# A change to a kernel

A Trainium2 kernel in raw Bass. Each change is traced through the code before it is run; then its result is given, and at the end why.

## The inputs

The reference program's inputs, by name, type and shape:

~~~text
L0_attn_x: float32 [2, 512, 256]
L0_attn_Wq: float32 [2048, 256]
L0_attn_Wk: float32 [2048, 256]
L0_attn_Wv: float32 [2048, 256]
L0_attn_Wo: float32 [256, 2048]
L0_ffn_router_w: float32 [32, 256]
L0_ffn_gate_w: float32 [32, 96, 256]
L0_ffn_up_w: float32 [32, 96, 256]
L0_ffn_down_w: float32 [32, 256, 96]
L1_attn_w_norm: float32 [256]
L1_attn_W_in: float32 [256, 1024]
L1_attn_conv_w: float32 [4, 512]
L1_attn_conv_b: float32 [512]
L1_attn_W_xp: float32 [512, 160]
L1_attn_W_dt: float32 [128, 512]
L1_attn_b_dt: float32 [512]
L1_attn_A_log: float32 [512, 16]
L1_attn_D: float32 [512]
L1_attn_W_out: float32 [512, 256]
L1_ffn_gate_cp: float32 [2033]
L1_ffn_up_cp: float32 [2033]
L1_ffn_down_cp: float32 [2033]
L2_attn_nu_log: float32 [32]
L2_attn_theta_log: float32 [32]
L2_attn_B_re: float32 [32, 256]
L2_attn_B_im: float32 [32, 256]
L2_attn_C_re: float32 [256, 32]
L2_attn_C_im: float32 [256, 32]
L2_attn_D: float32 [256]
L2_ffn_lut: float32 [16]
L2_ffn_gate_idx: int32 [688, 256]
L2_ffn_up_idx: int32 [688, 256]
L2_ffn_down_idx: int32 [256, 688]
L3_attn_w_q: float32 [256, 2048]
L3_attn_b_q: float32 [2048]
L3_attn_w_k: float32 [256, 2048]
L3_attn_b_k: float32 [2048]
L3_attn_w_v: float32 [256, 2048]
L3_attn_b_v: float32 [2048]
L3_attn_w_o: float32 [2048, 256]
L3_attn_b_o: float32 [256]
L3_ffn_router_scale: float32 [256]
L3_ffn_gate_w: float32 [256, 8]
L3_ffn_gate_up: float32 [8, 256, 512]
L3_ffn_down: float32 [8, 256, 256]
L3_ffn_per_expert_scale: float32 [8]
~~~

## The kernel

This version passes the check below. Parts that the changes do not touch are left out, as marked.

~~~python
from contextlib import ExitStack
import numpy as np
import concourse.bass as bass
from concourse import mybir
FP32 = mybir.dt.float32
FP32R = mybir.dt.float32r
BF16 = mybir.dt.bfloat16
INT32 = mybir.dt.int32
ACT = mybir.ActivationFunctionType
ALU = mybir.AluOpType
AXIS = mybir.AxisListType
P = 128
BATCH, T, D = 2, 512, 256
# ... lines 14 to 19 stand in the diff
E3, TOP3, I3 = 8, 2, 256
GROUPS = 8
F0 = E0 * I0 // GROUPS
F3 = E3 * I3 // GROUPS
CH, NS, RANK, TAPS = 512, 16, 128, 4
# ... lines 25 to 33 left out
LUT_COLS = KD * 2 * INTER2 + 6 * D
# ... lines 35 to 38 left out
        self.sem = ctx.enter_context(nc.semaphore(name))
        self.base = 0
    def at(self, n):
        return self.base + n
    def close(self, n):
        self.base = self.base + n
class Chain:
    def __init__(self, eng, count, start=0):
        self.eng, self.count, self.start, self.n = eng, count, start, 0
    def link(self, instruction):
        instruction.then_inc(self.count.sem, 1)
        self.n += 1
    def wait(self):
        self.eng.wait_ge(self.count.sem, self.count.at(self.start + self.n))
    def all(self, instruction):
        self.link(instruction)
        self.wait()
class Machine:
    def __init__(self, nc, ctx, dram):
        self.nc, self.ctx, self.dram = nc, ctx, dram
        self.signals = {}
        sb = lambda name, shape, dt=FP32: ctx.enter_context(nc.sbuf_tensor(name, shape, dt))
# ... lines 61 to 63 left out
        self.xnT_parts = [sb(f"xnT_{part}", [P, KD, T], FP32R) for part in ("high", "low")]
# ... lines 65 to 77 left out
        self.banks = ctx.enter_context(nc.psum_tensor("banks", [P, 6, 512], FP32))
    def sig(self, name):
        if name not in self.signals:
            self.signals[name] = Signal(self.nc, self.ctx, name)
        return self.signals[name]
# ... lines 83 to 90 left out
    def __init__(self, close=lambda: None, sync=None, tensor=None, vector=None, scalar=None, gpsimd=None):
        self.close, self.sync, self.tensor, self.vector, self.scalar, self.gpsimd = (
            close, sync, tensor, vector, scalar, gpsimd)
# ... lines 94 to 122 left out
def exact_product(nc, out, left, right, start, stop, **kw):
    for n, (a, b) in enumerate(((0, 0), (0, 1), (1, 0))):
        last = nc.tensor.matmul(out, left[a], right[b], start=start and n == 0, stop=stop and n == 2, **kw)
    return last
# ... lines 127 to 132 left out
def transition(m, ctx):
    nc, dram = m.nc, m.dram
    sb = m.local(ctx)
# ... lines 136 to 149 left out
    def load(sp):
        for b in range(BATCH):
            sp.dma_start(m.x_of[b][:], dram["x"][b].rearrange("(t p) d -> p t d", p=P))\
              .then_inc(m.sig(f"x_loaded{b}").sem, 16)
        for dst, src in constants:
            sp.dma_start(dst, src).then_inc(loaded.sem, 16)
# ... lines 156 to 162 left out
        chain = Chain(act, act_chain)
# ... lines 164 to 178 left out
        chain = Chain(dve, lru_chain)
# ... lines 180 to 204 left out
        chain = Chain(dve, lru_chain)
# ... lines 206 to 224 left out
    def close():
        for s, n in ((loaded, 16 * len(constants)), (lru_act, 3), (lru_dve, 3), (zeroed, 1)):
            s.close(n)
    return (Stage(sync=load, vector=zero, tensor=wait_constants), Stage(close, vector=vector, scalar=scalar),
            Stage(vector=powers))
class SplineRows:
    def __init__(self, m, ctx):
        sb = m.local(ctx)
        self.m = m
        self.rows = sb("spline_rows", [P, 8, 3, D])
        self.loaded, self.chain = m.sig("points_loaded"), m.sig("pool_chain")
# ... lines 236 to 240 left out
    def make(self, pool, interlude):
        m, nc = self.m, self.m.nc
        load = lambda n: pool.dma_start(self.coef[:, n % 2], m.dram["spline_coef"][n])\
            .then_inc(self.coef_loaded[n % 2].sem, 16)
        pool.dma_start(self.points[:], m.dram["spline_points"]).then_inc(self.loaded.sem, 16)
# ... lines 246 to 248 left out
        chain = Chain(pool, self.chain)
        for n in range(8):
            pool.wait_ge(self.coef_loaded[n % 2].sem, self.coef_loaded[n % 2].at(16 * (n // 2 + 1)))
            rows = self.rows[:, n]
            for j in range(WINDOW):
# ... lines 254 to 257 left out
                chain.wait()
# ... lines 259 to 262 left out
            chain.wait()
# ... lines 264 to 296 left out
        def close():
            turned.close(8)
            stored.close(8)
        return Stage(close, tensor=tensor, scalar=scalar)
class TableWeights:
# ... lines 302 to 304 left out
        sb = m.local(ctx)
# ... lines 306 to 312 left out
        self.loaded, self.chain = m.sig("table_loaded"), m.sig("table_chain")
        self.idx_loaded = [m.sig(f"idx_loaded{i}") for i in range(2)]
        self.read = m.sig("chunk_read")
    def load(self, sp, g, par):
        src = self.m.dram["lut_idx"][bass.ds(g, 1)].rearrange("a p f -> (a p) f")
        sp.dma_start(self.idx[:, par], src).then_inc(self.idx_loaded[par].sem, 16)
    def start(self, sp):
        sp.dma_start(self.table[:], self.m.dram["lut"].broadcast_to([P, LUT])).then_inc(self.loaded.sem, 16)
    def first(self, dve):
        dve.wait_ge(self.loaded.sem, self.loaded.at(16))
        low, high = (self.table[:].rearrange("p (j e) -> p e j", e=2)[:, e] for e in range(2))
        self.m.nc.vector.tensor_tensor(self.delta[:], high, low, ALU.subtract).then_inc(self.loaded.sem, 1)
    def part(self, dve, g, par, pair, quarter):
        nc, chain = self.m.nc, Chain(dve, self.chain, self.LINKS * g)
        carry = lambda n: nc.vector.memset(self.carrier[:, n:n + 1], 0.0)
        done = (0, 4, 4 + self.SPLIT, 8 + self.SPLIT)[quarter]
        chain.n = done
        tree, bits = self.leaves, self.bits
        if quarter == 0:
            dve.wait_ge(self.idx_loaded[par].sem, self.idx_loaded[par].at(16 * (pair + 1)))
# ... lines 333 to 335 left out
        if quarter == 1:
            chain.wait()
# ... lines 338 to 342 left out
        if quarter == 2:
            dve.wait_ge(self.leaves_ready.sem, self.leaves_ready.at(g + 1))
            chain.wait()
# ... lines 346 to 348 left out
        if quarter == 3:
            chain.wait()
# ... lines 351 to 353 left out
            chain.wait()
            carry(2)
            chain.link(nc.vector.copy_predicated(tree[:, 0], bits[:, 3], tree[:, 4]))
            chain.wait()
# ... lines 358 to 367 left out
    def close(self):
        self.bits_ready.close(GROUPS)
        self.leaves_ready.close(GROUPS)
        self.loaded.close(17)
        self.chain.close(GROUPS * self.LINKS)
        self.read.close(GROUPS)
        for s in self.idx_loaded:
            s.close(16 * GROUPS // 2)
# ... lines 376 to 382 left out
def normalise(m, b, layer, scalar_between=None, vector_between=None):
# ... lines 384 to 387 left out
    def vector(dve):
        chain = Chain(dve, ln_chain)
        if layer == 0:
            dve.wait_ge(m.sig(f"x_loaded{b}").sem, 16)
        if layer:
# ... lines 393 to 395 left out
            chain.wait()
        for t in range(NT):
            chain.link(nc.vector.bn_stats(m.stats[:, t], x[:, t]))
        chain.wait()
        for t in range(NT):
            chain.link(nc.vector.bn_aggr(m.mv[:, t], m.stats[:, t]))
        chain.wait()
# ... lines 403 to 412 left out
        for k in range(KD):
            dve.wait_ge(high_ready.sem, high_ready.at(k + 1))
            high, low = (part[:, k] for part in m.xnT_parts)
# ... lines 416 to 435 left out
    def close():
        for s, n in ((stepped, 1), (rooted, 1), (normed, NT), (turned, KD), (high_ready, KD), (low_ready, KD)):
            s.close(n)
    return Stage(close, vector=vector, scalar=scalar, tensor=tensor)
def wait_xnT(m, eng):
    for part in (m.sig("xnT_high"), m.sig("xnT_low")):
        eng.wait_ge(part.sem, part.at(KD))
SCORE_AT = {3: (0, 0), 2: (1, 0), 1: (2, 0), 0: (2, 2 * P)}
PROB_AT = {3: 0, 2: T, 1: T + 3 * P, 0: T + 5 * P}
PROB_COLS = 10 * P
TURNED_BANKS = ((0, 4 * P), (T, 3 * P), (T + 3 * P, 3 * P))
# ... lines 447 to 455 stand in the diff
    qk_ready, qk_rest_ready, max_ready = m.sig("qk_ready"), m.sig("qk_rest_ready"), m.sig("max_ready")
    exp_ready, probs_ready, v_ready = m.sig("exp_ready"), m.sig("probs_ready"), m.sig("v_ready")
    probsT_ready, y_ready, dve_chain = m.sig("probsT_ready"), m.sig("y_ready"), m.sig("dve_chain")
    rope_loaded = m.sig("rope_loaded")
# ... lines 460 to 478 stand in the diff
    yT, yT_low = sb("yT", [P, T], FP32R), sb("yT_low", [P, T], FP32R)
    row_max, neg_max = sb("row_max", [P, NT]), sb("neg_max", [P, NT])
    row_sum, row_inv = sb("row_sum", [P, NT]), sb("row_inv", [P, NT])
    if spline:
# ... lines 483 to 488 stand in the diff
    def prob_tile(i):
        return probs[:, PROB_AT[i]:PROB_AT[i] + (i + 1) * P]
    def turned_tile(k, of=None):
# ... lines 492 to 509 stand in the diff
        else:
            sp.dma_start(biases[:], m.dram["biases3"]).then_inc(rope_loaded.sem, 16)
            sp.dma_start(one_row[:], m.dram["ones"]).then_inc(rope_loaded.sem, 16)
            for half in range(2):
                sp.dma_start(bo_row[:, half, :], m.dram["bo"]).then_inc(rope_loaded.sem, 16)
# ... lines 515 to 534 stand in the diff
                for k in range(KD):
                    at = (which * KD + k) * HD
# ... lines 537 to 552 stand in the diff
                out = score_tile(i)
                q, key = slice(i * P, (i + 1) * P), slice(0, (i + 1) * P)
                if rotary:
                    nc.tensor.matmul(out, qkT[:, 0, q], qkT[:, 1, key], start=True, stop=False)
                else:
                    exact_product(nc, out, [a[:, 0, q] for a in (qkT, qkT_low)],
# ... lines 559 to 563 left out
        def turn():
            for k in range(NT):
                out = score_tile(3 - k)
                for i in range(k, NT):
                    last = nc.tensor.transpose(out[:, (i - k) * P:(i - k + 1) * P],
                                               prob_tile(i)[:, k * P:(k + 1) * P], m.ident[:])
                if k != 2:
                    last.then_inc(turned.sem, 1)
# ... lines 572 to 593 stand in the diff
            if not first:
                pe.wait_ge(probsT_ready.sem, probsT_ready.at(3 * h))
                if not rotary:
                    pe.wait_ge(probsT_low.sem, probsT_low.at(3 * h))
            score()
            if not final:
                project(h + 1, 1 - par)
# ... lines 601 to 623 stand in the diff
            clear_acc(m, pe)
        else:
            pe.wait_ge(rope_loaded.sem, rope_loaded.at(64))
            for h in range(2):
# ... lines 628 to 645 stand in the diff
                    last = nc.vector.scalar_tensor_tensor(
# ... lines 647 to 666 stand in the diff
                if n < 3:
                    dve.wait_ge(scored.sem, scored.at(3 * h + n + 1))
                chain.link(nc.vector.reduce_max(row_max[:, i:i + 1], score_tile(i), AXIS.X))
            chain.wait()
            nc.vector.tensor_scalar(neg_max[:], row_max[:], -QK_SCALE, None, ALU.mult)\
              .then_inc(max_ready.sem, 1)
            dve.wait_ge(exp_ready.sem, exp_ready.at(h + 1))
            chain.all(nc.vector.reciprocal(row_inv[:], row_sum[:]))
            for i in (3, 2, 1, 0):
                last = nc.vector.tensor_scalar(prob_tile(i), prob_tile(i), row_inv[:, i:i + 1], None,
                                               ALU.mult)
            last.then_inc(probs_ready.sem, 1)
        def store_low(h):
            if not rotary:
                for k, (at, cols) in enumerate(TURNED_BANKS):
                    dve.wait_ge(probsT_ready.sem, probsT_ready.at(3 * h + k + 1))
                    nc.vector.tensor_tensor(probsT_lows[:, at:at + cols], m.banks[:, k, 0:cols],
                                            probsT[:, at:at + cols].bitcast(FP32), ALU.subtract)\
                      .then_inc(probsT_low.sem, 1)
            dve.wait_ge(y_ready.sem, y_ready.at(h + 1))
            if rotary:
                last = nc.vector.scalar_tensor_tensor(yT_low[:], v_psum, 1.0 / 3.0, yT[:].bitcast(FP32),
                                                      ALU.mult, ALU.subtract)
            else:
                last = nc.vector.scalar_tensor_tensor(yT_low[:], v_psum, bias_of(h, 2), yT[:].bitcast(FP32),
# ... lines 692 to 728 stand in the diff
                last = nc.scalar.activation(prob_tile(i), score_tile(i), ACT.Exp, bias=neg_max[:, i:i + 1],
# ... lines 730 to 736 left out
        def store_y(h):
            act.wait_ge(attended.sem, attended.at(h + 1))
            if rotary:
                nc.scalar.activation(yT[:], v_psum, ACT.Copy, scale=1.0 / 3.0).then_inc(y_ready.sem, 1)
            else:
# ... lines 742 to 765 stand in the diff
        if ahead:
            ahead.second_high(act)
# ... lines 768 to 782 stand in the diff
                     (attended, HEADS), (added, HEADS + 1), (qk_ready, HEADS), (max_ready, HEADS), (exp_ready, HEADS),
# ... lines 784 to 791 stand in the diff
        else:
            rope_loaded.close(64)
            qk_high.close(2 * HEADS)
            v_low.close(HEADS)
# ... lines 796 to 801 stand in the diff
    return dram[bass.ds(h, 1)].rearrange("a p f -> (a p) f")
# ... lines 803 to 808 left out
        self.multiply, self.turn, self.add, self.activate = multiply, turn, add, activate
        self.store_turned, self.store_low, self.gate, self.close = store_turned, store_low, gate, close
        self.act_out, self.hidden = act_out, hidden
def gated_mlp_engines(m, shape, sb, first_bank, gate_up, down, scale_of, split, turned_banks=2):
# ... lines 813 to 815 left out
    F, R = shape.cols, len(shape.rows)
# ... lines 817 to 851 left out
    def turn(pe, n, par):
        pe.wait_ge(hidden_ready.sem, hidden_ready.at(n + 1))
        if turned_banks == 1 and n:
            pe.wait_ge(hiddenT_ready.sem, hiddenT_ready.at(n))
            pe.wait_ge(low_ready.sem, low_ready.at(n))
        for r, rows in enumerate(shape.rows):
            last = nc.tensor.transpose(turned_psum(par)[0:rows, r], hidden[par][:, r * P:r * P + rows], m.ident[:])
        last.then_inc(hidden_turned.sem, 1)
    def add(pe, n, t, par, gpar):
        pe.wait_ge(hiddenT_ready.sem, hiddenT_ready.at(n + 1))
        if split:
            pe.wait_ge(low_ready.sem, low_ready.at(n + 1))
            for r, rows in enumerate(shape.rows):
                left = [hiddenT[par][0:rows, r], hiddenT_low[par][0:rows, r]]
                last = exact_product(nc, m.acc_tile(t), left, [part[0:rows] for part in down(gpar, r)],
                                     False, False, skip_group_check=True)
# ... lines 868 to 879 left out
        last = nc.scalar.activation(hiddenT[par][:, 0:whole], turned_psum(par)[:, 0:whole], ACT.Copy)
# ... lines 881 to 884 left out
    def store_low(dve, n, par):
        dve.wait_ge(hiddenT_ready.sem, hiddenT_ready.at(n + 1))
        whole = sum(r == P for r in shape.rows)
        for rows, r in [(P, slice(0, whole))] + [(rows, slice(whole, R)) for rows in shape.rows[whole:]]:
            last = nc.vector.tensor_tensor(hiddenT_low[par][0:rows, r], turned_psum(par)[0:rows, r],
                                           hiddenT[par][0:rows, r].bitcast(FP32), ALU.subtract)
        last.then_inc(low_ready.sem, 1)
# ... lines 892 to 903 left out
    def close():
        n = NT * shape.groups
        for s in (gate_done, gated, hidden_ready, hidden_turned, hiddenT_ready, added):
            s.close(n)
        if split:
            low_ready.close(n)
# ... lines 910 to 912 left out
        self.load, self.route, self.begin_vector, self.choose = load, route, begin_vector, choose
        self.begin_scalar, self.first_high, self.second_high = begin_scalar, first_high, second_high
def mixture(m, layer, ctx, with_table=False, merged=True):
# ... lines 916 to 918 left out
    F, R = shape.cols, len(shape.rows)
# ... lines 920 to 926 left out
    dve_chain = m.sig("route_chain")
# ... lines 928 to 930 left out
    sb = m.local(ctx)
    GU = KD * 2 * F
    raw = [sb(f"experts{i}", [P, GU + R * D]) for i in range(2)]
    parts = [[sb(f"experts_{part}{i}", [P, GU + R * D], FP32R) for part in ("high", "low")] for i in range(2)]
# ... lines 935 to 949 left out
    multiply, turn, add = mlp.multiply, mlp.turn, mlp.add
    activate, store_turned, store_low, gate = mlp.activate, mlp.store_turned, mlp.store_low, mlp.gate
# ... lines 952 to 955 left out
    def load_router(sp):
        sp.dma_start(router[:], router_dram).then_inc(loaded.sem, 16)
        if layer == 3:
            sp.dma_start(router_scale[:], m.dram["router_scale"]).then_inc(loaded.sem, 16)
            sp.dma_start(per_expert[:], m.dram["per_expert"].broadcast_to([P, E])).then_inc(loaded.sem, 16)
    def sync(sp):
        def load(g, gpar):
            sp.dma_start(raw[gpar][:], head_rows(experts_dram, g)).then_inc(experts_loaded[gpar].sem, 16)
# ... lines 964 to 990 left out
    def tensor(pe):
# ... lines 992 to 994 left out
        def step(n, c, pair):
            if c < UNROLL:
                gpar, t, nxt = c // NT, c % NT, (c + 1) % UNROLL
            if n is not None and not (isinstance(n, int) and n == ITEMS - 1):
                if nxt % NT == 0:
                    pe.wait_ge(gu_split.sem, gu_split.at(2 * pair + (3 if nxt == 0 else 2)))
                multiply(nxt % NT, nxt % 2, nxt // NT)
            turn(pe, n, c % 2)
            if not (isinstance(n, int) and n == 0):
                prev = (c - 1) % UNROLL
                if prev % NT == 0:
                    pe.wait_ge(down_split.sem, down_split.at(2 * pair + 1 + prev // NT))
                add(pe, n - 1, prev % NT, prev % 2, prev // NT)
# ... lines 1008 to 1019 left out
        chain = Chain(dve, dve_chain)
# ... lines 1021 to 1035 left out
        chain = chains[0]
# ... lines 1037 to 1058 left out
        chain = chains[0]
# ... lines 1060 to 1076 left out
        def step(n, c, pair):
            nxt, nxt_pair = (c + 1) % UNROLL, pair + (c + 1) // UNROLL
            if not (isinstance(n, int) and n == ITEMS - 1):
                gate(dve, n + 1, 2 * nxt_pair + nxt // NT, nxt % NT, nxt % 2)
            store_low(dve, n, c % 2)
            if table:
                table.part(dve, 2 * pair + c // NT, c // NT, pair, c % NT)
# ... lines 1084 to 1115 left out
        def step_act(n, c, pair, final=False):
# ... lines 1117 to 1141 left out
        def low(columns, high, split, g, gpar):
            pool.wait_ge(high.sem, high.at(g + 1))
            nc.gpsimd.tensor_tensor(parts[gpar][1][:, columns], raw[gpar][:, columns],
                                    parts[gpar][0][:, columns].bitcast(FP32), ALU.subtract)\
              .then_inc(split.sem, 1)
# ... lines 1147 to 1165 left out
    def close():
        mlp.close()
        added.close(1)
        if table:
            table.close()
        loaded.close(16 * n_loads)
        for s in (routed, logits_in, exp_in):
            s.close(1)
        if layer == 3:
            stepped.close(1)
            rooted.close(1)
            scaled_router.close(1)
            square_step.close(NT)
        for s in experts_loaded:
            s.close(16 * GROUPS // 2)
        for s in (gu_high, gu_split, down_high, down_split):
            s.close(GROUPS)
# ... lines 1183 to 1185 left out
    nc, dram = m.nc, m.dram
# ... lines 1187 to 1199 left out
    dve_chain, rms_chain = m.sig("dve_chain"), m.sig("rms_chain")
# ... lines 1201 to 1208 left out
    sb = m.local(ctx)
# ... lines 1210 to 1217 left out
    split = sb("split", [3 * 2 * NS, T], BF16)
# ... lines 1219 to 1234 left out
    multiply, turn, add = mlp.multiply, mlp.turn, mlp.add
# ... lines 1236 to 1297 left out
        for which, stored, done in ((1, c_stored, c_spread), (0, b_stored, b_spread)):
# ... lines 1299 to 1313 left out
        for step in range(STEPS):
# ... lines 1315 to 1385 left out
        for step in range(STEPS):
# ... lines 1387 to 1397 left out
        chain = Chain(dve, rms_chain)
# ... lines 1399 to 1406 left out
        chain = Chain(dve, dve_chain)
# ... lines 1408 to 1458 left out
        for step in range(STEPS):
# ... lines 1460 to 1483 left out
        for step in range(STEPS):
# ... lines 1485 to 1488 left out
    def close():
        mlp.close()
        inflow_ready.close(KC * NS)
        for s, n in ((in_weights, 16), (loaded, 16 * len(loads)), (square_step, NT), (stepped, 1), (rooted, 1),
                     (scaled, NT), (turned, KD), (xmT_ready, KD), (projected, 2 * KC), (xs_ready, KC),
                     (z_ready, KC), (conv_ready, KC), (u_ready, KC), (low_rank, 1), (dt_in, 1), (bc_split, 1),
                     (b_spread, NS), (c_spread, NS), (first_tap, KC), (padded, 1), (b_stored, NS), (c_stored, NS), (dt_done, KC), (dt_parts, KC),
                     (softplus_step, 3), (delta_ready, 1), (decay_ready, KC * NS), (scanned, KC * NS + DECAYS),
                     (product_ready, KC * NS), (summed, KC * NS + PRODUCTS), (y_taken, KC), (gated_y, KC),
                     (joined, KC)):
            s.close(n)
# ... lines 1500 to 1504 left out
def linear_recurrence(m, b, ctx):
    nc, dram = m.nc, m.dram
# ... lines 1507 to 1511 left out
    sb = m.local(ctx)
    w_b, w_c = sb("w_b", [P, KD, N2]), sb("w_c", [N2, D])
    h = sb("h", [N2, T])
    GU = KD * 2 * INTER2
    pieces = [(0, GU // 2), (GU // 2, GU), (GU, LUT_COLS)]
    parts = [sb(f"lut_{part}", [P, LUT_COLS], FP32R) for part in ("high", "low")]
# ... lines 1518 to 1525 left out
    multiply, turn, add = mlp.multiply, mlp.turn, mlp.add
    activate, store_turned, gate = mlp.activate, mlp.store_turned, mlp.gate
    store_low = mlp.store_low
    lru_psum = m.banks[0:N2, 4 + 1, :]
    def sync(sp):
        sp.dma_start(w_b[:], dram["lru_b"]).then_inc(loaded.sem, 16)
        sp.dma_start(w_c[:], dram["lru_c"]).then_inc(loaded.sem, 16)
        sp.dma_start(skip[:], dram["lru_d"].broadcast_to([P, D])).then_inc(skip_loaded.sem, 16)
# ... lines 1534 to 1582 left out
    def scalar(act):
        def high(piece):
            at = slice(*pieces[piece])
            nc.scalar.activation(parts[0][:, at], m.lut_w[:, at], ACT.Copy).then_inc(piece_high.sem, 1)
# ... lines 1587 to 1594 left out
    def gpsimd(pool):
        for n, piece in enumerate((0, 2, 1)):
            at = slice(*pieces[piece])
            pool.wait_ge(piece_high.sem, piece_high.at(n + 1))
            nc.gpsimd.tensor_tensor(parts[1][:, at], m.lut_w[:, at], parts[0][:, at].bitcast(FP32),
                                    ALU.subtract).then_inc(piece_split.sem, 1)
# ... lines 1601 to 1606 left out
    def close():
        mlp.close()
        piece_high.close(3)
        piece_split.close(3)
        loaded.close(32)
        skip_loaded.close(16)
        skip_step.close(1)
        for s, n in ((projected, 1), (h_ready, STEPS + 1), (stepped, STEPS)):
            s.close(n)
# ... lines 1616 to 1632 left out
    def close():
        joined.close(2)
        stored.close(32)
    return Stage(close, sync=sync, tensor=tensor, vector=vector), Stage(sync=last_sync)
def attention_layer(m, b, layer, ctx, before=()):
    experts, ahead = mixture(m, layer, ctx)
    first, first_scalar, heads = attention(m, layer, ctx, ahead=ahead)
    norm = normalise(m, b, layer, first_scalar)
    run(m, first, *before, norm, heads, experts)
def hybrid_stack_kernel(nc, dram, out):
    with ExitStack() as ctx:
        m = Machine(nc, ctx, dram)
        before = []
        for b in range(BATCH):
            if b == 0:
                with ExitStack() as rows_ctx:
                    spline = SplineRows(m, rows_ctx)
                    constants, decay, powers = transition(m, rows_ctx)
                    with ExitStack() as layer_ctx:
                        first, first_scalar, heads = attention(m, 0, layer_ctx, spline)
# ... lines 1653 to 1671 left out
def shape_constants():
# ... lines 1673 to 1678 left out
    cos, sin = np.cos(theta.astype(np.float64)), np.sin(theta.astype(np.float64))
# ... lines 1680 to 1688 left out
    base, frac, at = spline_grid()
# ... lines 1690 to 1705 left out
    at = i - 1 - base[:, None]
    assert at.max() + 3 < WINDOW
    return base, frac, at
def spline_rows_of():
    half, q, p = np.meshgrid(np.arange(2), np.arange(4), np.arange(P), indexing="ij")
    return (4 * (half * P + p) + q).reshape(8, P)
def by_rows(w, rows=P):
    return np.ascontiguousarray(w.reshape(-1, rows, w.shape[-1]).transpose(1, 0, 2))
def laid_out(v):
    out = {"x": v["L0_attn_x"]}
    order = np.concatenate([np.arange(0, 32), np.arange(64, 96), np.arange(32, 64), np.arange(96, 128)])
# ... lines 1717 to 1726 stand in the diff
        both = np.stack([gate, up], 1).reshape(KD, P, 2, GROUPS, -1)
        return np.ascontiguousarray(both.transpose(3, 1, 0, 2, 4).reshape(GROUPS, P, -1))
    def down(w):
        w = w.reshape(GROUPS, -1, P, D)
        return np.ascontiguousarray(w.transpose(0, 2, 1, 3).reshape(GROUPS, P, -1))
    experts = lambda gate_up, down: np.ascontiguousarray(np.concatenate([gate_up, down], 2))
# ... lines 1733 to 1767 left out
def kernel(**inputs):
# ... lines 1769 to 1774 left out
    dram = {name[3:]: nc.dram_tensor(name, a.shape, mybir.dt.from_np(a.dtype), kind="ExternalInput").ap()
# ... lines 1776 to 1780 left out
~~~

## The check

Each version is built for the chip and then run in the instruction-level simulator with its race detector on. The run must end, and the outputs must be finite and agree with the reference within bounds. A version can fail by a data race, a semaphore race, a deadlock, NaN or inf, wrong values, a read of memory that it has not written, or a refusal by the build. The simulator fills memory that was never written with NaN and refuses most reads of bytes that still belong to an earlier tile.

## Change 1, to the kernel above

~~~diff
--- before.py
+++ after.py
@@ -14,6 +14,8 @@
 NT = T // P
 KD = D // P
 HEADS, HD = 16, 128
+PAIRS = HEADS // 2
+LOOP = 4
 QK_SCALE = float(HD) ** -0.5
 MASKED = -1e30
 E0, TOP0, I0 = 32, 4, 96
@@ -447,9 +449,12 @@
 def attention(m, layer, ctx, spline=None, ahead=None):
     nc = m.nc
     rotary = layer == 0
-    heads_dram = m.dram[f"heads{layer}"]
+    heads_dram, values_dram = m.dram[f"heads{layer}"], m.dram[f"values{layer}"]
     loaded = [m.sig(f"head_loaded{i}") for i in range(2)]
-    qkv_high, qkv_split, wo_high, wo_split = m.sig("qkv_high"), m.sig("qkv_split"), m.sig("wo_high"), m.sig("wo_split")
+    values_loaded = [m.sig(f"values_loaded{i}") for i in range(2)]
+    qk_split_high, qk_split, wo_high, wo_split = (m.sig("qk_weights_high"), m.sig("qk_weights_split"),
+                                                  m.sig("wo_high"), m.sig("wo_split"))
+    values_high, values_split = m.sig("values_high"), m.sig("values_split")
     qk_high, v_low, probsT_low, y_low = m.sig("qk_high"), m.sig("v_low"), m.sig("probsT_low"), m.sig("y_low")
     qk_projected, v_projected, scored = m.sig("qk_projected"), m.sig("v_projected"), m.sig("scored")
     turned, attended, added = m.sig("turned"), m.sig("attended"), m.sig("head_added")
@@ -460,19 +465,22 @@
     CHAIN_QK = 3 if rotary else 0
     CHAIN_SOFTMAX = 5
     sb = m.local(ctx)
-    QKV = 3 * KD * HD
-    raw = [sb(f"head{i}", [P, QKV + D]) for i in range(2)]
-    parts = [[sb(f"head_{part}{i}", [P, QKV + D], FP32R) for part in ("high", "low")] for i in range(2)]
+    QK = 2 * KD * HD
+    VALUES = KD * 2 * HD
+    raw = [sb(f"head{i}", [P, QK + D]) for i in range(2)]
+    raw_values = [sb(f"values{i}", [P, VALUES]) for i in range(2)]
+    parts = [[sb(f"head_{part}{i}", [P, QK + D], FP32R) for part in ("high", "low")] for i in range(2)]
+    values_parts = [[sb(f"values_{part}{i}", [P, VALUES], FP32R) for part in ("high", "low")] for i in range(2)]
     qkT = sb("qkT", [P, 2, T], FP32 if rotary else FP32R)
-    v = [sb(f"v{i}", [P, NT, HD], FP32 if rotary else FP32R) for i in range(2)]
+    v = [sb(f"v{i}", [P, NT, 2 * HD], FP32 if rotary else FP32R) for i in range(2)]
     if not rotary:
         qkT_low = sb("qkT_low", [P, 2, T], FP32R)
-        v_lows = [sb(f"v_low{i}", [P, NT, HD], FP32R) for i in range(2)]
+        v_lows = [sb(f"v_low{i}", [P, NT, 2 * HD], FP32R) for i in range(2)]
         probsT_lows = sb("probsT_low", [P, PROB_COLS], FP32R)
         biases = sb("biases", [P, HEADS, 3])
         bo_row, one_row = sb("bo_row", [1, 2, D]), sb("one_row", [1, P])
     if rotary:
-        rot = sb("rot", [64, 2, 2, T])
+        rot = sb("rot", [64, 2, T])
         rope_cos, rope_sin = sb("rope_cos", [64, T]), sb("rope_sin", [64, T])
     probs = sb("probs", [P, PROB_COLS])
     probsT = sb("probsT", [P, PROB_COLS], FP32 if rotary else FP32R)
@@ -483,6 +491,7 @@
         spline.allocate(sb)
     bias_of = lambda h, which: biases[:, bass.ds(h, 1), which:which + 1].rearrange("p a n -> p (a n)")
     qk_psum, v_psum = m.banks[:, 3:5, :], m.banks[:, 5, :]
+    halves_until = lambda h, c: h + 3 if not (isinstance(h, int) and h >= HEADS - 2) else HEADS
     def score_tile(i):
         b, at = SCORE_AT[i]
         return m.banks[:, b, at:at + (i + 1) * P]
@@ -492,18 +501,30 @@
         return (probsT if of is None else of)[:, PROB_AT[3 - k]:PROB_AT[3 - k] + (NT - k) * P]
     def load(sp, h, par):
         sp.dma_start(raw[par][:], head_rows(heads_dram, h)).then_inc(loaded[par].sem, 16)
-    def high_qkv(act, h, par, use):
+    def load_values(sp, pair, par):
+        sp.dma_start(raw_values[par][:], head_rows(values_dram, pair)).then_inc(values_loaded[par].sem, 16)
+    def high_qk(act, par, use):
         act.wait_ge(loaded[par].sem, loaded[par].at(16 * use))
-        nc.scalar.activation(parts[par][0][:, 0:QKV], raw[par][:, 0:QKV], ACT.Copy).then_inc(qkv_high.sem, 1)
-    def low(pool, columns, high, split, h, par):
-        pool.wait_ge(high.sem, high.at(h + 1))
-        nc.gpsimd.tensor_tensor(parts[par][1][:, columns], raw[par][:, columns],
-                                parts[par][0][:, columns].bitcast(FP32), ALU.subtract).then_inc(split.sem, 1)
-    low_qkv = lambda pool, h, par: low(pool, slice(0, QKV), qkv_high, qkv_split, h, par)
-    low_wo = lambda pool, h, par: low(pool, slice(QKV, QKV + D), wo_high, wo_split, h, par)
+        nc.scalar.activation(parts[par][0][:, 0:QK], raw[par][:, 0:QK], ACT.Copy).then_inc(qk_split_high.sem, 1)
+    def high_values(act, par, use):
+        act.wait_ge(values_loaded[par].sem, values_loaded[par].at(16 * use))
+        nc.scalar.activation(values_parts[par][0][:], raw_values[par][:], ACT.Copy).then_inc(values_high.sem, 1)
+    def low_qk(pool, h, par):
+        pool.wait_ge(qk_split_high.sem, qk_split_high.at(h + 1))
+        nc.gpsimd.tensor_tensor(parts[par][1][:, 0:QK], raw[par][:, 0:QK], parts[par][0][:, 0:QK].bitcast(FP32),
+                                ALU.subtract).then_inc(qk_split.sem, 1)
+    def low_wo(pool, h, par):
+        pool.wait_ge(wo_high.sem, wo_high.at(h + 1))
+        nc.gpsimd.tensor_tensor(parts[par][1][:, QK:], raw[par][:, QK:], parts[par][0][:, QK:].bitcast(FP32),
+                                ALU.subtract).then_inc(wo_split.sem, 1)
+    def low_values(pool, pair, par):
+        pool.wait_ge(values_high.sem, values_high.at(pair + 1))
+        nc.gpsimd.tensor_tensor(values_parts[par][1][:], raw_values[par][:], values_parts[par][0][:].bitcast(FP32),
+                                ALU.subtract).then_inc(values_split.sem, 1)
     def first_sync(sp):
-        load(sp, 0, 0)
-        load(sp, 1, 1)
+        for i in range(2):
+            load(sp, i, i)
+            load_values(sp, i, i)
         if rotary:
             sp.dma_start(rope_cos[:], m.dram["rope_cos"]).then_inc(rope_loaded.sem, 16)
             sp.dma_start(rope_sin[:], m.dram["rope_sin"]).then_inc(rope_loaded.sem, 16)
@@ -515,20 +536,30 @@
         if ahead:
             ahead.load(sp)
     def first_scalar(act):
-        high_qkv(act, 0, 0, 1)
-        nc.scalar.activation(parts[0][0][:, QKV:], raw[0][:, QKV:], ACT.Copy).then_inc(wo_high.sem, 1)
-        high_qkv(act, 1, 1, 1)
+        high_qk(act, 0, 1)
+        high_values(act, 0, 1)
+        nc.scalar.activation(parts[0][0][:, QK:], raw[0][:, QK:], ACT.Copy).then_inc(wo_high.sem, 1)
+        high_qk(act, 1, 1)
+        high_values(act, 1, 1)
     def first_gpsimd(pool):
-        low_qkv(pool, 0, 0)
+        low_qk(pool, 0, 0)
+        low_values(pool, 0, 0)
         low_wo(pool, 0, 0)
-        low_qkv(pool, 1, 1)
+        low_qk(pool, 1, 1)
+        low_values(pool, 1, 1)
     def sync(sp):
-        with sp.Fori(0, HEADS // 2 - 1) as i:
-            for par in range(2):
-                h = 2 * i + par
-                sp.wait_ge(qkv_split.sem, qkv_split.at(h + 1))
-                sp.wait_ge(wo_split.sem, wo_split.at(h + 1))
-                load(sp, h + 2, par)
+        def reload(h, c, pair):
+            sp.wait_ge(qk_split.sem, qk_split.at(h + 1))
+            sp.wait_ge(wo_split.sem, wo_split.at(h + 1))
+            load(sp, h + 2, c % 2)
+            if c % 2 == 0 and not (isinstance(pair, int) and pair + 2 >= PAIRS):
+                sp.wait_ge(values_split.sem, values_split.at(pair + 1))
+                load_values(sp, pair + 2, c // 2 % 2)
+        with sp.Fori(0, HEADS // LOOP - 1) as i:
+            for c in range(LOOP):
+                reload(LOOP * i + c, c, 2 * i + c // 2)
+        for h in range(HEADS - LOOP, HEADS - 2):
+            reload(h, h % LOOP, h // 2)
     def tensor(pe):
         def project_qk(par):
             for which in range(2):
@@ -537,16 +568,16 @@
                     last = exact_product(nc, qk_psum[:, which], [a[:, at:at + HD] for a in parts[par]],
                                          [a[:, k] for a in m.xnT_parts], k == 0, k == KD - 1)
             last.then_inc(qk_projected.sem, 1)
-        def project_v(par):
-            for t in range(NT):
+        def project_v(half, par):
+            for t in (2 * half, 2 * half + 1):
+                out = v_psum[:, (t % 2) * 2 * HD:(t % 2 + 1) * 2 * HD]
                 for k in range(KD):
-                    at = (2 * KD + k) * HD
-                    last = exact_product(nc, v_psum[:, t * P:(t + 1) * P],
-                                         [a[:, k, t * P:(t + 1) * P] for a in m.xnT_parts],
-                                         [a[:, at:at + HD] for a in parts[par]], k == 0, k == KD - 1)
+                    last = exact_product(nc, out, [a[:, k, t * P:(t + 1) * P] for a in m.xnT_parts],
+                                         [a[:, k * 2 * HD:(k + 1) * 2 * HD] for a in values_parts[par]],
+                                         k == 0, k == KD - 1)
             last.then_inc(v_projected.sem, 1)
         def project(h, par):
-            pe.wait_ge(qkv_split.sem, qkv_split.at(h + 1))
+            pe.wait_ge(qk_split.sem, qk_split.at(h + 1))
             project_qk(par)
         def score():
             for i in (3, 2, 1, 0):
@@ -572,22 +603,28 @@
         def add_head(par):
             for t in range(NT):
                 last = exact_product(nc, m.acc_tile(t), [a[:, t * P:(t + 1) * P] for a in (yT, yT_low)],
-                                     [a[:, QKV:] for a in parts[par]], False, False, skip_group_check=True)
+                                     [a[:, QK:] for a in parts[par]], False, False, skip_group_check=True)
             last.then_inc(added.sem, 1)
-        def attend(h, par):
+        def attend(h, c):
+            columns = slice(c % 2 * HD, (c % 2 + 1) * HD)
+            mine = v[c // 2 % 2]
             for k in range(NT):
                 if k < 3:
                     pe.wait_ge(probsT_ready.sem, probsT_ready.at(3 * h + k + 1))
                     if not rotary:
                         pe.wait_ge(probsT_low.sem, probsT_low.at(3 * h + k + 1))
                 if rotary:
-                    last = nc.tensor.matmul(v_psum[:, k * P:T], v[par][:, k], turned_tile(k),
+                    last = nc.tensor.matmul(v_psum[:, k * P:T], mine[:, k, columns], turned_tile(k),
                                             start=k == 0, stop=k == NT - 1)
                 else:
-                    last = exact_product(nc, v_psum[:, k * P:T], [v[par][:, k], v_lows[par][:, k]],
+                    last = exact_product(nc, v_psum[:, k * P:T],
+                                         [mine[:, k, columns], v_lows[c // 2 % 2][:, k, columns]],
                                          [turned_tile(k), turned_tile(k, probsT_lows)], k == 0, k == NT - 1)
             last.then_inc(attended.sem, 1)
-        def step(h, par, first=False, final=False):
+        def step(h, c, pair):
+            first, final = isinstance(h, int) and h == 0, isinstance(h, int) and h == HEADS - 1
+            with_values = not (isinstance(h, int) and h >= HEADS - 2)
+            par = c % 2
             pe.wait_ge(qk_ready.sem, qk_ready.at(h + 1))
             if rotary:
                 pe.wait_ge(qk_rest_ready.sem, qk_rest_ready.at(h + 1))
@@ -601,23 +638,24 @@
             elif ahead:
                 ahead.route(pe)
             if first:
-                pe.wait_ge(v_ready.sem, v_ready.at(1))
+                pe.wait_ge(v_ready.sem, v_ready.at(2))
                 if not rotary:
-                    pe.wait_ge(v_low.sem, v_low.at(1))
+                    pe.wait_ge(v_low.sem, v_low.at(2))
             else:
                 pe.wait_ge(y_ready.sem, y_ready.at(h))
                 pe.wait_ge(y_low.sem, y_low.at(h))
-            if not final:
-                project_v(1 - par)
-            pe.wait_ge(probs_ready.sem, probs_ready.at(h + 1))
-            turn()
+            if with_values:
+                pe.wait_ge(values_split.sem, values_split.at(pair + 2))
+                project_v(par, (c // 2 + 1) % 2)
             if not first:
                 pe.wait_ge(wo_split.sem, wo_split.at(h))
                 add_head(1 - par)
-            pe.wait_ge(v_ready.sem, v_ready.at(h + (1 if final else 2)))
+            pe.wait_ge(probs_ready.sem, probs_ready.at(h + 1))
+            turn()
+            pe.wait_ge(v_ready.sem, v_ready.at(halves_until(h, c)))
             if not rotary:
-                pe.wait_ge(v_low.sem, v_low.at(h + (1 if final else 2)))
-            attend(h, par)
+                pe.wait_ge(v_low.sem, v_low.at(halves_until(h, c)))
+            attend(h, c)
         pe.sem_inc(added.sem, 1)
         wait_xnT(m, pe)
         if rotary:
@@ -628,18 +666,24 @@
                 nc.tensor.matmul(m.acc[:, h, :], one_row[:], bo_row[:].rearrange("o a d -> o (a d)"), start=True,
                                  stop=False, skip_group_check=True)
         project(0, 0)
-        project_v(0)
-        step(0, 0, first=True)
-        with pe.Fori(0, HEADS // 2 - 1) as i:
-            step(2 * i + 1, 1)
-            step(2 * i + 2, 0)
-        step(HEADS - 1, 1, final=True)
+        pe.wait_ge(values_split.sem, values_split.at(1))
+        project_v(0, 0)
+        pe.wait_ge(v_ready.sem, v_ready.at(1))
+        if not rotary:
+            pe.wait_ge(v_low.sem, v_low.at(1))
+        project_v(1, 0)
+        step(0, 0, 0)
+        with pe.Fori(0, HEADS // LOOP - 1) as i:
+            for c in range(1, LOOP + 1):
+                step(LOOP * i + c, c % LOOP, 2 * i + c // 2)
+        for h in range(HEADS - LOOP + 1, HEADS):
+            step(h, h % LOOP, h // 2)
         pe.wait_ge(y_ready.sem, y_ready.at(HEADS))
         pe.wait_ge(y_low.sem, y_low.at(HEADS))
         pe.wait_ge(wo_split.sem, wo_split.at(HEADS))
         add_head(1)
     def vector(dve):
-        def spread_qk(h, par, at):
+        def spread_qk(h, at):
             if not rotary:
                 for which in range(2):
                     dve.wait_ge(qk_high.sem, qk_high.at(2 * h + which + 1))
@@ -647,20 +691,22 @@
                         qkT_low[:, which], qk_psum[:, which], bias_of(h, which),
                         qkT[:, which].bitcast(FP32), ALU.add, ALU.subtract)
                 last.then_inc(qk_ready.sem, 1)
-                dve.wait_ge(v_ready.sem, v_ready.at(h + 1))
-                flat = lambda a: a[:].rearrange("p t c -> p (t c)")
-                nc.vector.tensor_tensor(flat(v_lows[par]), v_psum, flat(v[par]).bitcast(FP32), ALU.subtract)\
-                  .then_inc(v_low.sem, 1)
                 return
             dve.wait_ge(qk_projected.sem, qk_projected.at(h + 1))
             chain = Chain(dve, dve_chain, at)
             sin = lambda a: rope_sin[a:a + 32].unsqueeze(1).broadcast_to([32, 2, T])
-            chain.link(nc.vector.tensor_tensor(rot[0:32, 0], qk_psum[32:64], sin(32), ALU.mult))
-            chain.link(nc.vector.tensor_tensor(rot[32:64, 0], qk_psum[0:32], sin(0), ALU.mult))
+            chain.link(nc.vector.tensor_tensor(rot[0:32], qk_psum[32:64], sin(32), ALU.mult))
+            chain.link(nc.vector.tensor_tensor(rot[32:64], qk_psum[0:32], sin(0), ALU.mult))
             cos = rope_cos[:].unsqueeze(1).broadcast_to([64, 2, T])
-            chain.link(nc.vector.tensor_tensor(rot[:, 1], qk_psum[0:64], cos, ALU.mult))
+            chain.link(nc.vector.tensor_tensor(qk_psum[0:64], qk_psum[0:64], cos, ALU.mult))
             chain.wait()
-            nc.vector.tensor_tensor(qkT[0:64], rot[:, 0], rot[:, 1], ALU.add).then_inc(qk_ready.sem, 1)
+            nc.vector.tensor_tensor(qkT[0:64], rot[:], qk_psum[0:64], ALU.add).then_inc(qk_ready.sem, 1)
+        def spread_v(n, half, par):
+            if not rotary:
+                dve.wait_ge(v_ready.sem, v_ready.at(n + 1))
+                pair_of = lambda a: a[:, 2 * half:2 * half + 2].rearrange("p t c -> p (t c)")
+                nc.vector.tensor_tensor(pair_of(v_lows[par]), v_psum, pair_of(v[par]).bitcast(FP32), ALU.subtract)\
+                  .then_inc(v_low.sem, 1)
         def softmax(h, at):
             chain = Chain(dve, dve_chain, at)
             for n, i in enumerate((3, 2, 1, 0)):
@@ -692,37 +738,41 @@
                                                       ALU.add, ALU.subtract)
             last.then_inc(y_low.sem, 1)
         per = CHAIN_QK + CHAIN_SOFTMAX
+        def head(h, c):
+            at = CHAIN_QK + per * h
+            softmax(h, at)
+            spread_qk(h + 1, at + CHAIN_SOFTMAX)
+            if not (isinstance(h, int) and h >= HEADS - 2):
+                spread_v(h + 2, c % 2, (c // 2 + 1) % 2)
+            store_low(h)
         if ahead:
             ahead.begin_vector(dve)
         dve.wait_ge(rope_loaded.sem, rope_loaded.at(32 if rotary else 64))
-        spread_qk(0, 0, 0)
-        with dve.Fori(0, HEADS // 2 - 1) as i:
-            for par in range(2):
-                h = 2 * i + par
-                at = CHAIN_QK + per * h
-                softmax(h, at)
-                spread_qk(h + 1, 1 - par, at + CHAIN_SOFTMAX)
-                store_low(h)
-        softmax(HEADS - 2, CHAIN_QK + per * (HEADS - 2))
-        spread_qk(HEADS - 1, 1, CHAIN_QK + per * (HEADS - 2) + CHAIN_SOFTMAX)
-        store_low(HEADS - 2)
+        spread_qk(0, 0)
+        spread_v(0, 0, 0)
+        spread_v(1, 1, 0)
+        with dve.Fori(0, HEADS // LOOP - 1) as i:
+            for c in range(LOOP):
+                head(LOOP * i + c, c)
+        for h in range(HEADS - LOOP, HEADS - 1):
+            head(h, h % LOOP)
         softmax(HEADS - 1, CHAIN_QK + per * (HEADS - 1))
         if ahead:
             ahead.choose(dve)
         store_low(HEADS - 1)
     def scalar(act):
-        def spread_rest(h, par):
+        def spread_rest(h):
+            act.wait_ge(qk_projected.sem, qk_projected.at(h + 1))
             if rotary:
-                act.wait_ge(qk_projected.sem, qk_projected.at(h + 1))
                 nc.scalar.activation(qkT[64:P], qk_psum[64:P], ACT.Copy).then_inc(qk_rest_ready.sem, 1)
             else:
-                act.wait_ge(qk_projected.sem, qk_projected.at(h + 1))
                 for which in range(2):
                     nc.scalar.activation(qkT[:, which], qk_psum[:, which], ACT.Identity,
                                          bias=bias_of(h, which)).then_inc(qk_high.sem, 1)
-            act.wait_ge(v_projected.sem, v_projected.at(h + 1))
-            nc.scalar.activation(v[par][:].rearrange("p t c -> p (t c)"), v_psum, ACT.Copy)\
-              .then_inc(v_ready.sem, 1)
+        def store_v(n, half, par):
+            act.wait_ge(v_projected.sem, v_projected.at(n + 1))
+            out = v[par][:, 2 * half:2 * half + 2].rearrange("p t c -> p (t c)")
+            nc.scalar.activation(out, v_psum, ACT.Copy).then_inc(v_ready.sem, 1)
         def exponentials(h):
             act.wait_ge(max_ready.sem, max_ready.at(h + 1))
             for i in (3, 2, 1, 0):
@@ -742,24 +792,33 @@
                 nc.scalar.activation(yT[:], v_psum, ACT.Identity, bias=bias_of(h, 2)).then_inc(y_ready.sem, 1)
         def high_wo(h, par):
             act.wait_ge(added.sem, added.at(h))
-            nc.scalar.activation(parts[par][0][:, QKV:], raw[par][:, QKV:], ACT.Copy).then_inc(wo_high.sem, 1)
-        def head(h, par, use=None):
+            nc.scalar.activation(parts[par][0][:, QK:], raw[par][:, QK:], ACT.Copy).then_inc(wo_high.sem, 1)
+        def head(h, c, turn_of):
+            par = c % 2
+            last_heads = isinstance(h, int) and h >= HEADS - 2
             exponentials(h)
-            spread_rest(h + 1, 1 - par)
+            spread_rest(h + 1)
+            if not last_heads:
+                store_v(h + 2, par, (c // 2 + 1) % 2)
             store_turned(h)
-            if use is not None:
-                high_qkv(act, h + 2, par, use)
+            if not last_heads:
+                high_qk(act, par, 2 * turn_of + c // 2 + 2)
+                if par == 0 and not (isinstance(h, int) and h >= HEADS - 4):
+                    high_values(act, c // 2 % 2, turn_of + 2)
             store_y(h)
             high_wo(h + 1, 1 - par)
         if ahead:
             ahead.begin_scalar(act)
         if not rotary:
             act.wait_ge(rope_loaded.sem, rope_loaded.at(64))
-        spread_rest(0, 0)
-        with act.Fori(0, HEADS // 2 - 1) as i:
-            for par in range(2):
-                head(2 * i + par, par, i + 2)
-        head(HEADS - 2, 0)
+        spread_rest(0)
+        store_v(0, 0, 0)
+        store_v(1, 1, 0)
+        with act.Fori(0, HEADS // LOOP - 1) as i:
+            for c in range(LOOP):
+                head(LOOP * i + c, c, i)
+        for h in range(HEADS - LOOP, HEADS - 1):
+            head(h, h % LOOP, h // LOOP)
         if ahead:
             ahead.first_high(act)
         exponentials(HEADS - 1)
@@ -768,15 +827,19 @@
         store_turned(HEADS - 1)
         store_y(HEADS - 1)
     def gpsimd(pool):
-        def lows(h, par):
-            low_qkv(pool, h + 2, par)
-            low_wo(pool, h + 1, 1 - par)
+        def lows(h, c, pair):
+            low_qk(pool, h + 2, c % 2)
+            if c % 2 == 0 and not (isinstance(pair, int) and pair + 2 >= PAIRS):
+                low_values(pool, pair + 2, c // 2 % 2)
+            low_wo(pool, h + 1, 1 - c % 2)
         if spline:
-            spline.make(pool, lambda h: lows(h, h % 2) if h < HEADS - 2 else None)
+            spline.make(pool, lambda h: lows(h, h % LOOP, h // 2) if h < HEADS - 2 else None)
         else:
-            with pool.Fori(0, HEADS // 2 - 1) as i:
-                for par in range(2):
-                    lows(2 * i + par, par)
+            with pool.Fori(0, HEADS // LOOP - 1) as i:
+                for c in range(LOOP):
+                    lows(LOOP * i + c, c, 2 * i + c // 2)
+            for h in range(HEADS - LOOP, HEADS - 2):
+                lows(h, h % LOOP, h // 2)
         low_wo(pool, HEADS - 1, 1)
     def close():
         for s, n in ((qk_projected, HEADS), (v_projected, HEADS), (scored, 3 * HEADS), (turned, 3 * HEADS),
@@ -784,8 +847,10 @@
                      (probs_ready, HEADS), (v_ready, HEADS), (probsT_ready, 3 * HEADS), (y_ready, HEADS),
                      (dve_chain, HEADS * (CHAIN_QK + CHAIN_SOFTMAX))):
             s.close(n)
-        for s in (qkv_high, qkv_split, wo_high, wo_split, y_low):
+        for s in (qk_split_high, qk_split, wo_high, wo_split, y_low):
             s.close(HEADS)
+        for s in (values_high, values_split):
+            s.close(PAIRS)
         if rotary:
             qk_rest_ready.close(HEADS)
             rope_loaded.close(32)
@@ -796,6 +861,8 @@
             probsT_low.close(3 * HEADS)
         for s in loaded:
             s.close(16 * HEADS // 2)
+        for s in values_loaded:
+            s.close(16 * PAIRS // 2)
     return (Stage(sync=first_sync, gpsimd=first_gpsimd), first_scalar,
             Stage(close, sync, tensor, vector, scalar, gpsimd))
 def head_rows(dram, h):
@@ -1717,10 +1784,15 @@
     def heads(mats, wo):
         parts = [w.reshape(KD, P, HEADS, HD).transpose(2, 1, 0, 3).reshape(HEADS, P, KD * HD) for w in mats]
         return np.ascontiguousarray(np.concatenate(parts + [wo.reshape(HEADS, HD, D)], 2))
+    def values(w):
+        w = w.reshape(KD, P, PAIRS, 2 * HD).transpose(2, 1, 0, 3)
+        return np.ascontiguousarray(w.reshape(PAIRS, P, KD * 2 * HD))
     q, k, w = (v[f"L0_attn_W{c}"].T.reshape(D, HEADS, HD) for c in "qkv")
-    out["heads0"] = heads([q[..., order], k[..., order], w], v["L0_attn_Wo"].T)
+    out["heads0"] = heads([q[..., order], k[..., order]], v["L0_attn_Wo"].T)
+    out["values0"] = values(w)
     q, k, w = (v[f"L3_attn_w_{c}"].reshape(D, HEADS, HD) for c in "qkv")
-    out["heads3"] = heads([q, k, w], v["L3_attn_w_o"])
+    out["heads3"] = heads([q, k], v["L3_attn_w_o"])
+    out["values3"] = values(w)
     out["biases3"] = np.ascontiguousarray(np.stack([v[f"L3_attn_b_{c}"].reshape(HEADS, HD).T for c in "qkv"], 2))
     out["bo"] = v["L3_attn_b_o"].reshape(1, D)
     def gate_up(gate, up):
~~~

### Trace

1. The hunks in order.
- Constants PAIRS=8, LOOP=4.
- Signals: `qkv_*` become `qk_weights_*`; new `values_loaded0/1`, `values_high`, `values_split`.
- Buffers: `raw`/`parts` shrink to 768 columns; new `raw_values`, `values_parts` (512 columns); `v`, `v_lows` grow to [P,4,256]; `rot` loses one plane.
- `halves_until`, and the load/high/low helpers.
- First-stage loads and splits; `sync` becomes 3 trips of 4 plus a tail.
- PE: `project_v(half, par)` into bank 5, `attend` by column half, `add_head` ahead of `turn`, new prologue.
- DVE: the rotary cosine product goes back into `qk_psum` (banks 3, 4); `spread_v`.
- ACT: `store_v`, `high_values`. Pool: `low_values`.
- `close` counts and host layouts `heads*`, `values*`.

2. Layout. `heads` now concatenates q, k and wo: 256+256+256 = 768 = `QK + D`. `values` gives PAIRS x P x (KD, 256), and the matmul slices `k * 2 * HD`, so the two agree. Head h of pair h//2 sits at columns `c % 2 * HD`. Each `out` is 256 fp32 and two fill bank 5 exactly. Can t=1's start damage t=0? It clears bits for the bank, but t=0 has finished both k. The Trainium skill's PSUM page says that `first_mm` clears bits and not data. Closed.

3. Raw values on the SP queue. Trips i=0..2 give h=0..11, and the tail gives h=12, 13. Values pair p+2 loads at even h, with pair = 2i or 2i+1, so pairs 2..7 load. At h=12, `pair + 2 >= PAIRS` skips. Each parity receives 4 loads = 64 increments, matching `16 * PAIRS // 2`. The reload waits `values_split.at(pair + 1)`, which follows both the ACT read and the Pool read of the old bytes. Only one load per parity is in flight. ACT waits for use `turn_of + 2`: pair 2 at i=0 waits 32, and pair 7 at i=2 waits 64. `high_qk` uses `2 * turn_of + c // 2 + 2`: h=0 gives 2, h=5 (i=1, c=1) gives 4, h=13 (turn 3, c=1) gives 8. All match.

4. Can `high_values` at head h overwrite weights that PE still reads? Pair p's halves are numbers 2p and 2p+1, projected at steps h-2 and h-1 for h=2p (the prologue for p=0). ACT has already passed `store_v(h + 2)`, waiting `v_projected.at(h + 3)`, so both are done. Pool writes the low part only after `values_high`. Closed.

5. PE indices. Step 0 uses (0,0,0). The loop passes h=4i+1..4i+4 with c%4 = 1,2,3,0 and pair `2 * i + c // 2`; for c=4 the pair is 2i+2, correct for h=4i+4. The loop ends at h=12; the tail is 13, 14, 15. `project_v(par, ...)` at h makes half h+2: h=0 makes half 0 of pair 1; h=5 (c=1) makes half 1 of pair 3, slot (0+1)%2 = 1; h=13 makes number 15. `values_split.at(pair + 2)` reaches 8 at pair 6. The v totals are 2+14 = 16 = HEADS, matching `close`.

6. Bank 5 reuse. The prologue waits `v_ready.at(1)` and, in layer 3, `v_low.at(1)` between the halves; step 0 waits 2. Later steps wait `y_ready.at(h)` and `y_low.at(h)` before `project_v`, so the previous y has been read by ACT and DVE. Before `attend`, `halves_until` gives 3 at h=0, 8 at h=5, 15 at h=12, and 16 at h=13, 14, 15. Thus half h+2 has been read out before `attend` overwrites the bank. No hole remains.

7. Reuse of `v`. `store_v(h + 2)` at h=2p writes the slot that held pair p-1, last read by `attend(h - 1)`. It waits for `project_v(h + 2)`, issued after `y_ready.at(h)`, which follows `attended` for h-1. `v_lows` is written later still, after `v_ready`. Closed.

8. Moving `add_head(h - 1)` before `turn`: its `yT` and `yT_low` are covered by the y waits just above, and weights by `wo_split.at(h)`. `store_y(h)` waits `attended.at(h + 1)`, which follows `add_head` on PE. `high_wo(h + 1)` waits `added.at(h + 1)`, that is the initial increment plus h additions. Closed.

9. Is there a wait cycle? ACT orders softmax exponentials, `spread_rest`, `store_v`, `store_turned`, `high_qk`, `high_values`, `store_y`, `high_wo`. Pool mirrors it: `low_qk`, `low_values`, `low_wo`. At reload h, SP needs `wo_split.at(h + 1)`, from `high_wo(h)` in head h-1, while `high_values` needs that load only in head h. PE needs pair+1 at step h, produced in the preceding pair's even head or the first stage. PE's `add_head(h - 1)` needs a split produced from head h-2. DVE's `spread_v(h + 2)` waits only for ACT's `store_v`, which precedes `store_turned`. No edge returns.

10. In-place rotary product. The new third link reads and writes `qk_psum[0:64]`, which links one and two read, with no wait between. Can it destroy their input? DVE is one queue, and the skill calls it strict FIFO; its Vector page says the next op does not start until the pipe empties, but warns that this does not make a same-engine read after write safe, and that an op that is not held starts earlier. Here the hazard is write after read. Link two starts in PSUM quadrant 0 after link one's quadrant 1, so it is held until link one finishes. Link three streams after link two has consumed its inputs. The real read after write, the final add, follows `chain.wait()` over all three links. What the race detector asks of a same-queue write after read is not printed, so some risk stays.

11. Legality and collision there. Every op has one PSUM tensor input, and the PSUM output is fp32. ACT's `qk_psum[64:P]` lies in quadrants 2 and 3, while DVE touches 0 and 1; the PSUM page says different quadrants of one bank may run together. PE's next project waits `qk_ready.at(h + 1)` and `qk_rest_ready`. Closed on those lines. `rot` is [64,2,T], matching all operands.

12. Chains: per head 3+5; `spread_qk(h + 1)` begins at 3+8h+5, and 16 heads give 128 links, as `close` counts. Layer 3 uses 5 per head.

13. Pool inside the spline: `lows(h, h % LOOP, h // 2)` for h<14, then `low_wo(15)`. Without spline, three trips plus 12 and 13 do the same. Values lows total 2+6 = 8 = PAIRS.

14. Space per partition: weights go from 24576 to 30720 bytes, `v` +4096, `rot` -4096, so layer 0 grows 6144; layer 3 grows 6144+4096+4096 = 14336. The other allocations are partly left out, so no total can be formed. The semaphore count rises by 4, also without a visible total.

15. Weighing: every count, slot and bank handover closes. The riskiest new access is the cosine write into `qk_psum[0:64]` after unwaited reads; it is closed by DVE's queue order, with `chain.wait()` before the result is used. The unseen space total is the second risk. The forecast is a pass.

Verdict before the run: it passes the check (chance of passing: 79 in 100).

### Result

The version failed with a data race.

~~~text
RaceCondition: Single-core race (core 0)
WRITE(banks) without proper synchronization with prior op READ(banks) which is DVE instruction #42, but this WRITE is only synchronized with DVE instructions through #40.
Prior Instruction I-872 : DVE TensorTensor wait:S[qk_projected]>=1 out=[dt.float32@rot_3_set:[[1024, 32], [1, 1024]]] in=[dt.float32@banks_set+99840:[[3072, 32], [1, 1024]], dt.float32@rope_sin_3_set+16384:[[512, 32], [0, 2], [1, 512]]] op=AluOpType.mult  update:S[dve_chain]++1
Current Instruction I-874 : DVE TensorTensor out=[dt.float32@banks_set+1536:[[3072, 64], [1, 1024]]] in=[dt.float32@banks_set+1536:[[3072, 64], [1, 1024]], dt.float32@rope_cos_3_set:[[512, 64], [0, 2], [1, 512]]] op=AluOpType.mult  update:S[dve_chain]++1
~~~

## Trying a fix

Step 10 names this hazard but leaves it to queue order: I-874, the in-place cosine product, writes `qk_psum[0:64]` while I-872, DVE #42, may still read `qk_psum[32:64]`; I-874 is synchronized only through #40. A `chain.wait()` before it must cover both sine products, keeping `rot` at one plane.

~~~diff
--- before.py
+++ after.py
@@ -699,4 +699,5 @@
             chain.link(nc.vector.tensor_tensor(rot[32:64], qk_psum[0:32], sin(0), ALU.mult))
             cos = rope_cos[:].unsqueeze(1).broadcast_to([64, 2, T])
+            chain.wait()
             chain.link(nc.vector.tensor_tensor(qk_psum[0:64], qk_psum[0:64], cos, ALU.mult))
             chain.wait()
~~~

The new wait counts both sine products through `dve_chain` before the cosine product writes. It adds no link, so 3 per head and the `close` total stand, and the third increment follows the wait. No buffer or semaphore is added, and the build already reached the run. The remaining risk is a later race among the new value handovers in layer 3, which the first race would have hidden; their recounted waits close, so a pass is likely. Chance of passing: 88 in 100.

The patched version passed the check.

The run confirms that one wait before the cosine product removes the reported race, and no later fault shows; the patched version was not run on a chip. The patch cures the fault and keeps `rot` at one plane, giving up any overlap of the cosine product with the sine products. "may still read" holds for the checker; by the Vector page's model, the first product has finished before the second starts. The printed code shows no other place to mend.

## Why change 1 failed

The deciding rule is the checker's, as the message and the passing repair show it: issue order on DVE does not order a write after an earlier read, and a wait on the semaphore that the readers increment does. Before the change the product went to `rot[:, 1]`, so no link overwrote `qk_psum`.

Harm on a chip is unclear. By the Trainium skill's Vector page, a model, link two is held until link one finishes, which orders the named pair. Printed lines do not show link three held behind link two, and whether its write could overtake that read is open.

The trace in hindsight. Step 10 went wrong. It found the exact place, noted "with no wait", then closed it with "Link three streams after link two has consumed its inputs". The pages do not establish that for link three. The Vector page, which the step itself cites, says that an op that is not held starts earlier. Link three's inputs start in quadrant 0, as link two's did, so on its inputs it is not held.

The step's hold of link two behind link one does follow the page's model, but the checker wants a semaphore wait and does not credit that hold.

The printed code showed the gap: `chain.wait()` stood only after the third link, and the diff removed `rot[:, 1]`, the separate destination that had made this harmless.

Step 15 ranked the write as the riskiest new access, yet called it "closed by DVE's queue order". The later `chain.wait()` that it adds protects only the final add. The bank handover of step 6 and the link count of step 12 hold, and the patched version leaves both as they were.

To carry over. When a change turns a separate destination into an in-place write, look for a semaphore wait between every earlier reader of those bytes and the write, even on the same engine; queue order did not satisfy this checker.
